# A change to a kernel

A Trainium2 kernel in raw Bass. Each change is traced through the code before it is run; then its result is given, and at the end why.

## The inputs

From the reference program:

~~~python
kernel_name = 'mk_hybrid_d1_jaxref_r8_73b810'
~~~

The reference program's inputs, by name, type and shape:

~~~text
L0_attn_a_x: float32 [8, 512, 128]
L0_attn_a_in_proj_w: float32 [4, 384, 128]
L0_attn_a_in_proj_b: float32 [4, 384]
L0_attn_a_out_proj_w: float32 [4, 128, 128]
L0_attn_a_out_proj_b: float32 [4, 128]
L0_attn_a_ffn1_w: float32 [4, 512, 128]
L0_attn_a_ffn1_b: float32 [4, 512]
L0_attn_a_ffn2_w: float32 [4, 128, 512]
L0_attn_a_ffn2_b: float32 [4, 128]
L0_attn_a_ln1_w: float32 [4, 128]
L0_attn_a_ln1_b: float32 [4, 128]
L0_attn_a_ln2_w: float32 [4, 128]
L0_attn_a_ln2_b: float32 [4, 128]
L0_attn_a_final_w: float32 [128]
L0_attn_a_final_b: float32 [128]
L0_attn_b_W_q: float32 [128, 128]
L0_attn_b_W_k: float32 [128, 128]
L0_attn_b_W_v: float32 [128, 128]
L0_attn_b_W_o: float32 [128, 128]
L0_ffn_centroids: float32 [8, 128]
L0_ffn_Wp: float32 [128, 128]
L0_ffn_bp: float32 [128]
L0_ffn_W1: float32 [8, 128, 512]
L0_ffn_b1: float32 [8, 512]
L0_ffn_W2: float32 [8, 512, 128]
L0_ffn_b2: float32 [8, 128]
~~~

## The kernel

This version passes the check below. Parts that the changes do not touch are left out, as marked.

~~~python
import math
from contextlib import ExitStack
import numpy as np
import concourse.bass as bass
from concourse import mybir
F32 = mybir.dt.float32
BF16 = mybir.dt.bfloat16
ALU = mybir.AluOpType
ACT = mybir.ActivationFunctionType
AX = mybir.AxisListType
P = 128
D = 128
T = 512
TT = T // P
JOBS = 8
H, HD = 16, 8
LAYERS = 4
FT = 4
E = 8
EPS = 1e-5
NEG = -3.0e38
NPART = 3
ROW_ALIBI = NPART * NPART * HD
N_ALIBI = 12
ROW_MAX = 96
ROWS = ROW_MAX + NPART
LOADS = NPART + NPART * NPART
PAIRS = H // 2
QUADS = H // 4
CPP = 5
CHUNKS = PAIRS * CPP
CPQ = 2 * CPP
HCOLS = 1280
SKEW = 2 * CPP
AP_QKV, AP_WO, AP_BV, AP_BO, AP_COL, AP_N = 0, 384, 512, 640, 768, 772
FP_W1, FP_W2, FP_B2, FP_COL, FP_N = 0, 512, 1024, 1152, 1158
BP_N = 6 * D
MP_C, MP_WP, MP_BP, MP_B1, MP_N = 0, 8, 136, 137, 137 + 32
def _plain(eng):
    eng.get_value_cache().nocache = True
def hybrid_kernel(nc, x, apack, fpack, final, bpack, mpack, b2e, w1e, w2e,
                  alibi, rope, out, part_scr):
    ctx = ExitStack()
    with ctx:
        def sb(name, shape, dt=F32):
            return ctx.enter_context(nc.sbuf_tensor(name, shape, dt))
        def sem(name):
            return ctx.enter_context(nc.semaphore(name))
# ... lines 49 to 52 left out
        mask_b = sb("mask_b", [P, P], BF16)
        half = sb("half", [P, TT])
        mhalf = sb("mhalf", [P, TT])
        ones = sb("ones", [P, P])
# ... lines 57 to 76 left out
        QS = [sb(f"QS{i}", [P, H, T], BF16) for i in range(2)]
        KS = [sb(f"KS{i}", [P, H, T], BF16) for i in range(2)]
        V = [sb(f"V{i}", [P, TT, H, HD + 1]) for i in range(3)]
        big = sb("big", [P, 12288])
        Pq = [big[:, n * 4 * HCOLS:(n + 1) * 4 * HCOLS].rearrange("p (h c) -> p h c", h=4) for n in range(2)]
        W1 = big[:, 0:4096].rearrange("p (e f) -> p e f", e=E)
        W2 = big[:, 4096:8192].rearrange("p (e f d) -> p e f d", e=E, f=FT)
        hT = [big[:, 8192 + 2048 * n:8192 + 2048 * (n + 1)].rearrange("p (f t) -> p f t", f=FT) for n in range(2)]
        mx = sb("mx", [P, H, 10])
        mneg = sb("mneg", [P, TT, H])
        mres = sb("mres", [P, TT, H])
        mparts = sb("mparts", [P, TT, P], BF16)
        mT = sb("mT", [NPART * H, T], BF16)
        spare = sb("spare", [P, 1])
        OT = sb("OT", [P, QUADS, T])
        rl = sb("rl", [P, H])
        attn = sb("attn", [P, TT, D])
        attnT = sb("attnT", [P, T])
        xload = resid[:].rearrange("p k (t d) -> p k t d", t=TT)
        xpT, sqT = qk[:, 0, :], qk[:, 1, :]
        cproj = sb("cproj", [P, E])
        cn = sb("cn", [P, 3, E])
        R = sb("R", [P, TT, E + 1])
# ... lines 100 to 105 left out
        bank = [ctx.enter_context(nc.psum_tensor(f"bank{i}", [P, T], F32)) for i in range(8)]
# ... lines 107 to 109 left out
        bankH, bankY = bank[0:4], bank[4:6]
        const_done = sem("const_done")
        const_zero = sem("const_zero")
        pv_clear = sem("pv_clear")
        load_const = sem("load_const")
        alibi_loaded = sem("alibi_loaded")
        alibi_cleared = sem("alibi_cleared")
        x_loaded = sem("x_loaded")
        xr_loaded = [sem(f"xr_loaded{n}") for n in range(2)]
        apack_loaded = sem("apack_loaded")
        fpack_loaded = sem("fpack_loaded")
        mw_loaded = sem("mw_loaded")
        bqs_ready = sem("bqs_ready")
        ln_step = sem("ln_step")
        rstd_ready = sem("rstd_ready")
        xn_ready = sem("xn_ready")
        xt_ready = sem("xt_ready")
        xnT_ready = sem("xnT_ready")
        init_step = sem("init_step")
# ... lines 129 to 138 left out
        p3_ready = sem("p3_ready")
        parts_stored = sem("parts_stored")
        stack_loaded = [sem(f"stack_loaded{g}") for g in range(QUADS)]
        a_ready = sem("a_ready")
# ... lines 143 to 157 left out
        o_ready = sem("o_ready")
        x_added = sem("x_added")
        h_ready = sem("h_ready")
        gelu_done = sem("gelu_done")
        y_ready = sem("y_ready")
        f_added = sem("f_added")
        eh_ready = sem("eh_ready")
        egelu_done = sem("egelu_done")
# ... lines 166 to 170 left out
        cproj_pow = sem("cproj_pow")
        cproj_ready = sem("cproj_ready")
        xp_ready = sem("xp_ready")
        xpT_ready = sem("xpT_ready")
# ... lines 175 to 182 left out
        out_ready = sem("out_ready")
# ... lines 184 to 186 left out
            def __init__(self, eng, s, n, each):
                self.eng, self.s, self.base, self.each, self.k = eng, s, n * each, each, 0
            def link(self, ins, wait=True):
                ins.then_inc(self.s, 1)
                self.k += 1
                assert self.k <= self.each
                if wait:
                    self.eng.wait_ge(self.s, self.base + self.k)
            def end(self):
                assert self.k == self.each, (self.k, self.each)
        def tiles(buf, J):
            if isinstance(J, int):
                return buf[:, J * TT:(J + 1) * TT, :]
            return buf[:, bass.ds(J * TT, TT), :]
        def tile1(buf, J, t):
            if isinstance(J, int):
                return buf[:, J * TT + t, :]
            return buf[:, bass.ds(J * TT + t, 1), :].rearrange("p a d -> p (a d)")
        A_CHUNKS = [[(0, 0, 3)], [(0, 0, 2), (0, 384, 0)], [(1, 0, 3)], [(1, 0, 2), (1, 384, 0)],
                    [(0, 0, 1), (1, 256, 1)]]
        B_CHUNKS = [[(0, 0, 0)], [(0, 0, 1), (0, 384, 3)], [(1, 0, 0)], [(1, 0, 1), (1, 384, 3)],
                    [(0, 0, 2), (1, 256, 2)]]
        KT_COL = [0, 512, 1024, 896]
        def iterations(base, job_a, job_b, extras):
            for i in range(-2, JOBS + 1):
                for pos in range(CHUNKS):
                    a_glob = (i + 1) * CHUNKS + pos + SKEW
                    ja, ca = divmod(a_glob, CHUNKS)
                    for what, rel, at in extras:
                        if at == (pos, 0) and 0 <= i + rel < JOBS:
                            what(base, i + rel)
                    if 0 <= ja < JOBS and job_a:
                        job_a(base, ja, ca)
                    if 0 <= i < JOBS and job_b:
                        job_b(base, i, pos)
                    for what, rel, at in extras:
                        if at == (pos, 1) and 0 <= i + rel < JOBS:
                            what(base, i + rel)
        ROPE_EACH = 4
        @block.tensor
        def _(pe):
            mm = nc.tensor.matmul
            def transposes(X, L):
                pe.wait_ge(xn_ready, L + 1)
                for t in range(TT):
                    last = nc.tensor.transpose(bankF[:, t * P:(t + 1) * P], xn[:, t, :], ident[:])
                last.then_inc(xt_ready, 1)
            def attention(base, X0, L0, rope_job):
                w = bp_sb if rope_job else ap_sb
                wq, wk, wv, wo = ([0, 256, 512, 640] if rope_job else [0, 128, 256, AP_WO])
                def xt(b, j):
                    if j >= 1:
                        pe.wait_ge(v_ready, b + j)
                    transposes(X0 + j, L0 + j)
                def project(b, j, k):
                    if k == 0:
                        pe.wait_ge(xnT_ready, X0 + j + 1)
                    else:
                        pe.wait_ge(qk_ready, 2 * (b + j) + 1)
                    mm(bankF[:], ap_sb[:, k * D:(k + 1) * D], xnT[:], start=True, stop=True).then_inc(proj_ready, 1)
                def project_rope(b, j, k):
                    if k == 0:
                        pe.wait_ge(xnT_ready, X0 + j + 1)
                    else:
                        pe.wait_ge(rproj_used, ROPE_EACH * j + k)
                    mm(bankF[:], bp_sb[:, k * D:(k + 1) * D], xnT[:], start=True, stop=True).then_inc(rproj_ready, 1)
                def project_v(b, j):
                    if rope_job:
                        pe.wait_ge(rproj_used, ROPE_EACH * (j + 1))
                        wv = bp_sb[:, 4 * D:5 * D]
                    else:
                        pe.wait_ge(qk_ready, 2 * (b + j) + 2)
                        wv = ap_sb[:, 2 * D:3 * D]
                    for t in range(TT):
                        last = mm(bankF[:, t * D:(t + 1) * D], xnT[:, t * P:(t + 1) * P], wv, start=True, stop=True)
                    last.then_inc(proj_ready, 1)
# ... lines 263 to 288 left out
                def pv(b, j, g):
                    pe.wait_ge(exp_done, CHUNKS * (b + j) + CPQ * (g + 1))
                    if g == 0:
                        pe.wait_ge(v_ready, b + j + 1)
                    if j > 0 or g > 0:
                        pe.wait_ge(ot_done, QUADS * (b + j) + g)
                    for kt in range(TT):
                        for h in range(4):
                            last = mm(bankPV[32 * h:32 * h + HD + 1, kt * P:T], V[j % 3][:, kt, 4 * g + h, :],
                                      Pq[g % 2][:, h, KT_COL[kt]:KT_COL[kt] + T - kt * P],
                                      start=(kt == 0), stop=(kt == TT - 1))
                    last.then_inc(pv_done, 1)
                def ot_transposes(b, j, t):
                    if t == 0:
                        pe.wait_ge(ot_done, QUADS * (b + j + 1))
                        if j + 1 < JOBS:
                            pe.wait_ge(mT_ready, b + j + 2)
                        else:
                            pe.wait_ge(x_added, 2 * (b + j) - 1)
                    else:
                        pe.wait_ge(norm_done, TT * (b + j) + t)
                    for g in range(QUADS):
                        last = nc.tensor.transpose(bankR[:, g * P:(g + 1) * P], OT[:, g, t * P:(t + 1) * P], ident[:])
                    last.then_inc(otT_ready, 1)
                def attn_transposes(b, j):
                    pe.wait_ge(norm_done, TT * (b + j + 1))
                    for t in range(TT):
                        last = nc.tensor.transpose(bankR[:, t * P:(t + 1) * P], attn[:, t, :], ident[:])
                    last.then_inc(attnT_made, 1)
                def out_project(b, j):
                    pe.wait_ge(attnT_ready, b + j + 1)
                    wo = bp_sb[:, 5 * D:6 * D] if rope_job else ap_sb[:, AP_WO:AP_WO + D]
                    for t in range(TT):
                        last = mm(bankR[:, t * D:(t + 1) * D], attnT[:, t * P:(t + 1) * P], wo, start=True, stop=True)
                    last.then_inc(o_ready, 1)
                def max_transposes(b, j):
                    pe.wait_ge(mparts_ready, b + j + 1)
                    if j >= 2:
                        pe.wait_ge(x_added, 2 * (b + j - 2) + 1)
                    elif j == 1:
                        pe.wait_ge(mT_ready, b + 1)
                    for t in range(TT):
                        last = nc.tensor.transpose(mT_ps[:, t * P:(t + 1) * P],
                                                   mparts[:, t, :], ident_b[:])
                    last.then_inc(mT_made, 1)
# ... lines 334 to 345 left out
            def hidden(xT, w1, f, banks_free, ready):
                banks_free()
                for ft in range(FT):
                    last = mm(bankH[ft][:], w1(ft), xT[:], start=True, stop=True).then_inc(ready, 1)
            def ffn(L):
                F0 = L * JOBS
                X0, L0 = 16 * L + JOBS, 16 * L + 2 * JOBS
                def xt(j):
                    if j >= 1:
                        pe.wait_ge(xnT_ready, X0 + j)
                    transposes(X0 + j, L0 + j)
                def up(j):
                    pe.wait_ge(xnT_ready, X0 + j + 1)
                    if j == 0:
                        pe.wait_ge(fpack_loaded, 16 * (L + 1))
                    if j >= 1:
                        pe.wait_ge(gelu_done, FT * (F0 + j))
                    for ft in range(FT):
                        mm(bankH[ft][:], fp_sb[:, FP_W1 + ft * P:FP_W1 + (ft + 1) * P], xnT[:],
                           start=True, stop=True).then_inc(h_ready, 1)
                def down(j):
                    pe.wait_ge(gelu_done, FT * (F0 + j + 1))
                    if j >= 2:
                        pe.wait_ge(f_added, 2 * (F0 + j - 1) - 1)
                    for t in range(TT):
                        for ft in range(FT):
                            last = mm(bankY[j % 2][:, t * D:(t + 1) * D], hT[j % 2][:, ft, t * P:(t + 1) * P],
                                      fp_sb[:, FP_W2 + ft * D:FP_W2 + (ft + 1) * D],
                                      start=(ft == 0), stop=(ft == FT - 1))
                    last.then_inc(y_ready, 1)
                xt(0)
                for j in range(JOBS):
                    up(j)
                    if j + 1 < JOBS:
                        xt(j + 1)
                    if j >= 1:
                        down(j - 1)
                down(JOBS - 1)
            def experts(round_, X0, L0):
                def xt(M):
                    pe.wait_ge(xnT_ready, X0 + M)
                    pe.wait_ge(xn_ready, L0 + M + 1)
                    for t in range(TT):
                        last = nc.tensor.transpose(bankF[:, t * P:(t + 1) * P], xn[:, t, :], ident[:])
                    last.then_inc(xt_ready, 1)
                def up(M, xT, e):
                    EI = M * E + e
                    pe.wait_ge(egelu_done, FT * EI)
                    for ft in range(FT):
                        mm(bankH[ft][:], W1[:, e, ft * P:(ft + 1) * P], xT[:],
                           start=True, stop=True).then_inc(eh_ready, 1)
                def down(M, e, first):
                    EI = M * E + e
                    pe.wait_ge(egelu_done, FT * (EI + 1))
                    if not (first and e < 2):
                        pe.wait_ge(ey_used, EI - 1)
                    for t in range(TT):
                        for ft in range(FT):
                            last = mm(bankY[e % 2][:, t * D:(t + 1) * D], hT[e % 2][:, ft, t * P:(t + 1) * P],
                                      W2[:, e, ft, :], start=(ft == 0), stop=(ft == FT - 1))
                    last.then_inc(ey_ready, 1)
                def route(M, xT):
                    pe.wait_ge(b2_added, M)
                    mm(bankR[:], mp_sb[:, MP_WP:MP_WP + D], xT[:], start=True, stop=True).then_inc(xp_ready, 1)
                def route2(M):
                    pe.wait_ge(xpT_ready, 2 * (M + 1))
                    for t in range(TT):
                        mm(bankR[:, t * 16:t * 16 + E], xpT[:, t * P:(t + 1) * P], cproj[:], start=True, stop=True)
                        last = mm(bankR[:, t * 16 + E:t * 16 + E + 1], sqT[:, t * P:(t + 1) * P], ones[:, 0:1],
                                  start=True, stop=True)
                    last.then_inc(r_ready, 1)
                def bias1(M, p):
                    pe.wait_ge(comb_ready, M + 1)
                    for t in range(TT):
                        last = nc.tensor.transpose(bankR[0:E, t * P:(t + 1) * P], comb[p][:, t, :], ident[:])
                    last.then_inc(combT_made, 1)
                def bias2(M):
                    pe.wait_ge(combT_ready, M + 1)
                    for t in range(TT):
                        last = mm(bankR[:, t * D:(t + 1) * D], combT[:, t * P:(t + 1) * P], b2_sb[:],
                                  start=True, stop=True)
                    last.then_inc(b2_ready, 1)
                if round_ == 0:
                    pe.wait_ge(c_step, 1)
                    pe.wait_ge(xn_ready, L0 + 1)
                    mm(bankR[:, 0:E], ones[:], cn[:, 0, :], start=True, stop=True).then_inc(c_made, 1)
                    pe.wait_ge(cproj_ready, 1)
                pe.wait_ge(mw_loaded, 32 * (round_ + 1))
                M0 = round_ * JOBS
                xt(M0)
                def job(M, p, first, last):
                    xT = [xnT, xnT2][p]
                    pe.wait_ge(xnT_ready, X0 + M + 1)
                    route(M, xT)
                    up(M, xT, 0)
                    route2(M)
                    up(M, xT, 1)
                    down(M, 0, first)
                    up(M, xT, 2)
                    down(M, 1, first)
                    bias1(M, p)
                    up(M, xT, 3)
                    bias2(M)
                    down(M, 2, first)
                    for e in range(4, E):
                        up(M, xT, e)
                        down(M, e - 1, first)
                        if e == 5 and not last:
                            xt(M + 1)
                    down(M, E - 1, first)
# ... lines 456 to 475 left out
        def _(act):
            A = nc.scalar.activation
            def evac_x(X, dst):
                act.wait_ge(xt_ready, X + 1)
                A(dst[:], bankF[:], ACT.Copy).then_inc(xnT_ready, 1)
            def attention(base, X0, rope_job):
                def xnt(b, j):
                    act.wait_ge(xt_ready, X0 + j + 1)
                    if rope_job:
                        A(xnT[:], bankF[:], ACT.Copy).then_inc(xnT_ready, 1)
                    else:
                        A(xnT[:], bankF[:], ACT.Identity, bias=ap_sb[:, AP_COL + 1:AP_COL + 2],
                          scale=ap_sb[:, AP_COL:AP_COL + 1]).then_inc(xnT_ready, 1)
                def evac_qk(b, j, k):
                    act.wait_ge(proj_ready, 3 * (b + j) + k + 1)
                    if k == 0:
                        act.wait_ge(p3_ready, 2 * (b + j))
                    if k == 0:
                        A(qk[:, 0, :], bankF[:], ACT.Identity, bias=bqs[:], scale=1.0 / math.sqrt(HD)).then_inc(qk_ready, 1)
                    else:
                        A(qk[:, 1, :], bankF[:], ACT.Identity,
                          bias=ap_sb[:, AP_COL + 3:AP_COL + 4]).then_inc(qk_ready, 1)
                def exps(b, j, c):
                    pair, k = divmod(c, CPP)
                    g = pair // 2
                    if c % CPQ == 0 and (j > 0 or g >= 2):
                        act.wait_ge(pv_done, QUADS * (b + j) + g - 1)
                    act.wait_ge(b_ready, CHUNKS * (b + j) + c + 1)
                    bk = bankB[(CHUNKS * j + c) % 3]
                    h0 = 2 * (pair % 2)
                    if k < 4:
                        dst = Pq[g % 2][:, h0 + k // 2, (k % 2) * T:(k % 2) * T + T]
                        src = bk[:]
                    else:
                        dst = Pq[g % 2][:, h0:h0 + 2, 2 * T:HCOLS]
                        src = bk[:].rearrange("p (h c) -> p h c", h=2)
                    A(dst, src, ACT.Exp).then_inc(exp_done, 1)
                def evac_ot(b, j, g):
                    act.wait_ge(pv_done, QUADS * (b + j) + g + 1)
                    if g == 0 and j > 0:
                        act.wait_ge(otT_ready, TT * (b + j))
                    A(OT[:, g, :], bankPV[:], ACT.Copy).then_inc(ot_done, 1)
                def evac_attn(b, j):
                    act.wait_ge(attnT_made, b + j + 1)
                    A(attnT[:], bankR[:], ACT.Copy).then_inc(attnT_ready, 1)
                extras = [(xnt, 2, (1, 1))]
                if not rope_job:
                    extras += [(lambda b, j, k=k: evac_qk(b, j, k), 2, (4 + 3 * k, 1)) for k in range(2)]
                extras += [(lambda b, j: evac_ot(b, j, 3), -1, (4, 1))]
                extras += [(lambda b, j, g=g: evac_ot(b, j, g), 0, (10 * g + 14, 1)) for g in range(3)]
                extras += [(evac_attn, -1, (16, 1))]
                iterations(base, None, exps, extras)
# ... lines 528 to 536 left out
                def ffn_x(j):
                    act.wait_ge(xt_ready, X0 + j + 1)
                    if j == 0:
                        act.wait_ge(fpack_loaded, 16 * (L + 1))
                    else:
                        act.wait_ge(h_ready, FT * (F0 + j))
                    A(xnT[:], bankF[:], ACT.Identity, bias=fp_sb[:, FP_COL + 1:FP_COL + 2],
                      scale=fp_sb[:, FP_COL:FP_COL + 1]).then_inc(xnT_ready, 1)
                def ffn_gelu(j):
                    if j >= 2:
                        act.wait_ge(y_ready, F0 + j - 1)
                    for ft in range(FT):
                        act.wait_ge(h_ready, FT * (F0 + j) + ft + 1)
                        A(hT[j % 2][:, ft, :], bankH[ft][:], ACT.Gelu,
                          bias=fp_sb[:, FP_COL + 2 + ft:FP_COL + 3 + ft]).then_inc(gelu_done, 1)
# ... lines 552 to 556 left out
            def experts(round_, X0):
                def job(M, p, first, last):
                    act.wait_ge(xp_ready, M + 1)
                    A(xpT, bankR[:], ACT.Identity, bias=mp_sb[:, MP_BP:MP_BP + 1]).then_inc(xpT_ready, 1)
                    A(sqT, bankR[:], ACT.Square, bias=mp_sb[:, MP_BP:MP_BP + 1]).then_inc(xpT_ready, 1)
                    for e in range(E):
                        EI = M * E + e
                        if not (first and e < 2):
                            act.wait_ge(ey_ready, EI - 1)
                        for ft in range(FT):
                            act.wait_ge(eh_ready, FT * EI + ft + 1)
                            A(hT[e % 2][:, ft, :], bankH[ft][:], ACT.Gelu,
                              bias=mp_sb[:, MP_B1 + e * FT + ft:MP_B1 + e * FT + ft + 1]).then_inc(egelu_done, 1)
                        if e == 2:
                            act.wait_ge(combT_made, M + 1)
                            A(combT[:], bankR[0:E, :], ACT.Copy).then_inc(combT_ready, 1)
                        if e == 5 and not last:
                            evac_x(X0 + M + 1, [xnT2, xnT][p])
                M0 = round_ * JOBS
# ... lines 576 to 588 left out
        def _(dve):
            v = nc.vector
            def ln_stats(n, J, src=None):
                ch = Chain(dve, ln_step, n, 3)
                rows = tiles(xs, J) if src is None else src
                for t in range(TT):
                    row = tile1(xs, J, t) if src is None else src[:, t, :]
                    last = v.bn_stats(stats[:, t, :], row)
                ch.link(last)
                v.tensor_copy(spare[:], half[:, 0:1])
                for t in range(TT):
                    last = v.bn_aggr(mv[:, t, :], stats[:, t, :])
                ch.link(last)
                ch.link(v.tensor_scalar(veps[:], mv[:, :, 1], EPS, None, ALU.add), wait=False)
                ch.end()
            def ln_apply(n, J, src=None, dst=None):
                dve.wait_ge(rstd_ready, n + 1)
                for t in range(TT):
                    row = tile1(xs, J, t) if src is None else src[:, t, :]
                    to = xn[:, t, :] if dst is None else dst[:, t, :]
                    last = v.tensor_scalar(to, row, mv[:, t, 0:1], rstd[:, t:t + 1], ALU.subtract, ALU.mult)
                last.then_inc(xn_ready, 1)
            def attention(base, X0, L0, j0_stream, rope_job):
                def lns(b, j):
                    ln_stats(L0 + j, j)
                def lna(b, j):
                    if j >= 1:
                        dve.wait_ge(xt_ready, X0 + j)
                    ln_apply(L0 + j, j)
                def split1(b, j, k):
                    dve.wait_ge(qk_ready, 2 * (b + j) + k + 1)
                    dve.wait_ge(parts_stored, 96 * (b + j))
                    v.tensor_copy(parts[:, k, 0, :], qk[:, k, :]).then_inc(p1_ready, 1)
                def split2(b, j, k):
                    dve.wait_ge(r1_ready, 2 * (b + j) + k + 1)
                    v.tensor_copy(parts[:, k, 1, :], resid[:, k, :]).then_inc(p2_ready, 1)
                def rotate(b, j, n):
                    k = n // 2
                    dve.wait_ge(rproj_ready, ROPE_EACH * j + n + 1)
                    if n % 2 == 0:
                        if k == 0:
                            dve.wait_ge(p3_ready, 2 * (b + j))
                        v.tensor_tensor(qk[:, k, :], bankF[:], rope_sb[:, 2 * k, :], ALU.mult).then_inc(rproj_used, 1)
                    else:
                        v.tensor_tensor(rtmp[:, k, :], bankF[:], rope_sb[:, 2 * k + 1, :],
                                        ALU.mult).then_inc(rproj_used, 1)
                        dve.wait_ge(rproj_used, ROPE_EACH * j + n + 1)
                        v.tensor_tensor(qk[:, k, :], qk[:, k, :], rtmp[:, k, :], ALU.add).then_inc(qk_ready, 1)
                        split1(b, j, k)
                def take_v(b, j):
                    dve.wait_ge(proj_ready, (96 + j + 1) if rope_job else 3 * (b + j) + 3)
                    dst = V[j % 3][:, :, :, 0:HD]
                    src = bankF[:].rearrange("p (t h d) -> p t h d", t=TT, h=H)
                    if j >= 3:
                        dve.wait_ge(pv_done, QUADS * (b + j - 2))
                    if rope_job:
                        v.tensor_copy(dst, src).then_inc(v_ready, 1)
                    else:
                        bias = ap_sb[:, AP_BV:AP_BV + D].rearrange("p (h d) -> p h d", h=H)
                        v.tensor_tensor(dst, src, bias.unsqueeze(1).broadcast_to([P, TT, H, HD]),
                                        ALU.add).then_inc(v_ready, 1)
                def maxima(b, j, c):
                    pair, k = divmod(c, CPP)
                    dve.wait_ge(a_ready, CHUNKS * (b + j) + c + 1)
                    bk = bankA[c % 2]
                    if k < 4:
                        h = 2 * pair + k // 2
                        dst = mx[:, h, 4 * (k % 2):4 * (k % 2) + 4]
                        src = bk[:].rearrange("p (n c) -> p n c", n=4)
                    else:
                        dst = mx[:, 2 * pair:2 * pair + 2, 8:10]
                        src = bk[:].rearrange("p (h n c) -> p h n c", h=2, n=2)
                    v.tensor_reduce(dst, src, axis=AX.X, op=ALU.max).then_inc(a_used, 1)
# ... lines 662 to 675 left out
                def evac_max(b, j):
                    dve.wait_ge(mT_made, b + j + 1)
                    if j >= 1:
                        dve.wait_ge(m_loaded, 48 * (b + j))
                    v.tensor_copy(mT[:], mT_ps[0:NPART * H, :]).then_inc(mT_ready, 1)
                def normalise(b, j, t):
                    dve.wait_ge(otT_ready, TT * (b + j) + t + 1)
                    heads = bankR[:].rearrange("p (h c) -> p h c", h=H)
                    ch = Chain(dve, norm_step, TT * (b + j) + t, 1)
                    ch.link(v.reciprocal(rl[:], heads[:, :, HD]))
                    ch.end()
                    if t == 0 and j > 0:
                        dve.wait_ge(attnT_made, b + j)
                    v.tensor_tensor(attn[:, t, :].rearrange("p (h d) -> p h d", h=H), heads[:, :, 0:HD],
                                    rl[:].unsqueeze(2).broadcast_to([P, H, HD]), ALU.mult).then_inc(norm_done, 1)
                def add_x(b, j):
                    dve.wait_ge(o_ready, b + j + 1)
                    rows = tiles(xs, j)
                    o = bankR[:].rearrange("p (t d) -> p t d", t=TT)
                    v.tensor_tensor(rows, rows, o, ALU.add).then_inc(x_added, 1)
                    dve.wait_ge(x_added, 2 * (b + j) + 1)
                    if rope_job:
                        v.tensor_copy(spare[:], half[:, 0:1]).then_inc(x_added, 1)
                    else:
                        bo = ap_sb[:, AP_BO:AP_BO + D].unsqueeze(1).broadcast_to([P, TT, D])
                        v.tensor_tensor(rows, rows, bo, ALU.add).then_inc(x_added, 1)
                extras = []
                if rope_job:
                    extras += [(lambda b, j, n=n: rotate(b, j, n), 2, (4 + 2 * n, 1)) for n in range(4)]
                    extras += [(lambda b, j: split2(b, j, 0), 2, (11, 1)), (take_v, 2, (13, 1)),
                               (lambda b, j: split2(b, j, 1), 2, (15, 1))]
                else:
# ... lines 708 to 716 left out
            def ffn(L):
                F0, X0, L0 = L * JOBS, 16 * L + JOBS, 16 * L + 2 * JOBS
                def ln(j):
                    ln_stats(L0 + j, j)
                    dve.wait_ge(xt_ready, X0 + j)
                    ln_apply(L0 + j, j)
                def add(j):
                    dve.wait_ge(y_ready, F0 + j + 1)
                    rows = tiles(xs, j)
                    y = bankY[j % 2][:].rearrange("p (t d) -> p t d", t=TT)
                    v.tensor_tensor(rows, rows, y, ALU.add).then_inc(f_added, 1)
                    dve.wait_ge(f_added, 2 * (F0 + j) + 1)
                    b2 = fp_sb[:, FP_B2:FP_B2 + D].unsqueeze(1).broadcast_to([P, TT, D])
                    v.tensor_tensor(rows, rows, b2, ALU.add).then_inc(f_added, 1)
                dve.wait_ge(x_added, 2 * (F0 + JOBS))
                dve.wait_ge(fpack_loaded, 16 * (L + 1))
                ln(0)
                for j in range(JOBS):
                    if j + 1 < JOBS:
                        ln(j + 1)
                    if j >= 1:
                        add(j - 1)
                add(JOBS - 1)
                dve.wait_ge(f_added, 2 * (F0 + JOBS))
            def experts(round_, X0, L0):
                ROUTE = 22
                cnb = cn[:, 2, :]
                def route(M, p):
# ... lines 745 to 748 left out
                    def b8(x):
                        return x.unsqueeze(2).broadcast_to([P, TT, E])
                    def row8(x):
                        return x.unsqueeze(1).broadcast_to([P, TT, E])
# ... lines 753 to 778 left out
                    def e88(x):
                        return x.rearrange("p t (e j) -> p t e j", e=E)
                    v.tensor_tensor(e88(lt), aj, ae, ALU.is_lt)
                    ch.link(v.tensor_tensor(e88(eq), aj, ae, ALU.is_equal))
                    trib = tri[:].rearrange("p e j -> p (e j)").unsqueeze(1).broadcast_to([P, TT, E * E])
                    ch.link(v.tensor_tensor(rk, eq, trib, ALU.mult))
                    ch.end()
                    return lt, eq, rk, sel, a, root, tt_, w, mn, ws
                def route2(M, p, vals):
                    lt, eq, rk, sel, a, root, tt_, w, mn, ws = vals
                    ch = Chain(dve, c_step, M, 11)
                    ch.base = ch.base + 4
                    def b8(x):
                        return x.unsqueeze(2).broadcast_to([P, TT, E])
                    ch.link(v.tensor_tensor(lt, lt, rk, ALU.add))
                    ch.link(v.tensor_reduce(sel, lt.rearrange("p t (e j) -> p t e j", e=E), axis=AX.X, op=ALU.add))
# ... lines 795 to 806 left out
                def ln(M, J):
                    ln_stats(L0 + M, J)
                    dve.wait_ge(xt_ready, X0 + M)
                    ln_apply(L0 + M, J)
                def job(M, J, p, last):
                    vals = route(M, p)
                    route2(M, p, vals)
                    for e in range(E):
                        EI = M * E + e
                        if e == 1:
                            dve.wait_ge(b2_ready, M + 1)
                            rows = tiles(xs, J)
                            v.tensor_tensor(rows, rows, bankR[:].rearrange("p (t d) -> p t d", t=TT),
                                            ALU.add).then_inc(b2_added, 1)
                            dve.wait_ge(b2_added, M + 1)
                        dve.wait_ge(ey_ready, EI + 1)
                        for t in range(TT):
                            row = tile1(xs, J, t)
                            ins = v.scalar_tensor_tensor(out=row, in0=bankY[e % 2][:, t * D:(t + 1) * D],
                                                         scalar=comb[p][:, t, e:e + 1], in1=row,
                                                         op0=ALU.mult, op1=ALU.add)
                        ins.then_inc(ey_used, 1)
                        dve.wait_ge(ey_used, EI + 1)
                        if e == 3 and not last:
                            ln(M + 1, J + 1)
                    if round_ == 1:
                        v.tensor_copy(spare[:], half[:, 0:1]).then_inc(out_ready, 1)
                M0 = round_ * JOBS
                ln(M0, 0)
                if round_ == 0:
                    n = [0]
                    def step(ins):
                        n[0] += 1
                        ins.then_inc(cproj_step, 1)
                        dve.wait_ge(cproj_step, n[0])
                    c = mp_sb[:, MP_C:MP_C + E]
# ... lines 843 to 848 left out
                    step(v.tensor_scalar(cn[:, 1, :], cn[:, 1, :], 1e-7, None, ALU.max))
                    step(v.reciprocal(cn[:, 1, :], cn[:, 1, :]))
                    step(v.tensor_scalar(cn[:, 1, :], cn[:, 1, :], 0.95, 1.0, ALU.mult, ALU.min))
                    step(v.tensor_tensor(cproj[:], c, cn[:, 1, :], ALU.mult))
                    step(v.tensor_tensor(cn[:, 2, :], cn[:, 2, :], cn[:, 1, :], ALU.mult))
                    step(v.tensor_tensor(cn[:, 2, :], cn[:, 2, :], cn[:, 1, :], ALU.mult))
                    step(v.tensor_scalar(cn[:, 2, :], cn[:, 2, :], 0.99, None, ALU.min))
                    ch.link(v.tensor_scalar(cn[:, 1, :], cn[:, 2, :], -1.0, 1.0, ALU.mult, ALU.add))
                    ch.link(v.tensor_copy(cn[:, 0, :], cn[:, 2, :]))
                    v.tensor_copy(spare[:], half[:, 0:1]).then_inc(cproj_ready, 1)
                job(M0, 0, 0, False)
                job(M0 + 1, 1, 1, False)
                with dve.Fori(0, 2) as it:
                    _plain(dve)
                    job(M0 + 2 + it * 2, 2 + it * 2, 0, False)
                    job(M0 + 3 + it * 2, 3 + it * 2, 1, False)
                job(M0 + 6, 6, 0, False)
                job(M0 + 7, 7, 1, True)
            v.memset(bankPV[:], 0.0).then_inc(pv_clear, 1)
            dve.wait_ge(const_done, 11)
            dve.wait_ge(load_const, 16 * 6)
            dve.wait_ge(x_loaded, 16)
            for j in range(JOBS):
                ln_stats(j, j)
                ln_apply(j, j, dst=tiles(xs, j))
                dve.wait_ge(xn_ready, j + 1)
            with dve.Fori(0, LAYERS) as L:
                _plain(dve)
                dve.wait_ge(apack_loaded, 16 * (L + 1))
                attention(L * JOBS, 16 * L, 16 * L + JOBS, 0, False)
                ffn(L)
            for j in range(JOBS):
                rows = tiles(xs, j)
                ln_stats(72 + j, j)
                ln_apply(72 + j, j, dst=rows)
                dve.wait_ge(xn_ready, 73 + j)
                ch = Chain(dve, fin_step, j, 3)
                fw = fin_sb[:, 0:D].unsqueeze(1).broadcast_to([P, TT, D])
                fb = fin_sb[:, D:2 * D].unsqueeze(1).broadcast_to([P, TT, D])
                ch.link(v.tensor_tensor(rows, rows, fw, ALU.mult))
                ch.link(v.tensor_tensor(rows, rows, fb, ALU.add))
# ... lines 890 to 893 left out
            attention(32, 72, 88, 0, True)
            dve.wait_ge(x_added, 80)
            experts(1, 72, 88)
        @block.gpsimd
        def _(pool):
# ... lines 899 to 912 left out
            g.affine_select(out=tri[:], in_=tri[:], compare_op=ALU.is_gt, fill=0.0, base=0,
                            pattern=[[1, E], [-1, E]], channel_multiplier=0).then_inc(const_done, 1)
            g.memset(half[:], 0.5).then_inc(const_done, 1)
            g.memset(mhalf[:], -0.5).then_inc(const_done, 1)
            g.memset(ones[:], 1.0).then_inc(const_done, 1)
# ... lines 918 to 934 left out
            def rsqrt(n, ex=None):
                pool.wait_ge(ln_step, 3 * n + 3)
                g.tensor_tensor(rstd[:], veps[:], mhalf[:], ALU.pow).then_inc(rstd_ready, 1)
            def attention(base, L0):
                def split(b, j, k):
                    n = 2 * (b + j) + k
                    pool.wait_ge(p1_ready, n + 1)
                    g.tensor_tensor(resid[:, k, :], qk[:, k, :], parts[:, k, 0, :], ALU.subtract).then_inc(r1_ready, 1)
                def split3(b, j, k):
                    n = 2 * (b + j) + k
                    pool.wait_ge(p2_ready, n + 1)
                    g.tensor_tensor(parts[:, k, 2, :], resid[:, k, :], parts[:, k, 1, :],
                                    ALU.subtract).then_inc(p3_ready, 1)
                extras = [(lambda b, j: split(b, j, 0), 2, (5, 1)), (lambda b, j: split(b, j, 1), 2, (8, 1)),
                          (lambda b, j: split3(b, j, 0), 2, (10, 1)), (lambda b, j: split3(b, j, 1), 2, (13, 1)),
                          (lambda b, j: rsqrt(L0 + j), 3, (36, 1))]
                rsqrt(L0)
                iterations(base, None, None, extras)
            def experts(round_, L0):
                def job(M, last):
                    pool.wait_ge(route_step, 22 * M + 2)
                    g.tensor_tensor(s4[:, 1, :], s4[:, 0, :], half[:], ALU.pow).then_inc(route_pow, 1)
                    pool.wait_ge(route_step, 22 * M + 20)
                    g.tensor_tensor(s8[:, 5, :, :], s8[:, 4, :, :],
                                    half[:].unsqueeze(2).broadcast_to([P, TT, E]), ALU.pow).then_inc(route_pow, 1)
                    if not last:
                        rsqrt(L0 + M + 1)
# ... lines 962 to 982 left out
            for j in range(JOBS):
                rsqrt(72 + j)
            pool.wait_ge(x_added, 2 * LAYERS * JOBS)
            for i in range(2):
                g.dma_start(QS[i][ROW_ALIBI:ROW_ALIBI + N_ALIBI, :, :], alibi[2]).then_inc(alibi_cleared, 16)
# ... lines 988 to 991 left out
        def _(sp):
            xv = x.rearrange("b (t p) d -> p (b t) d", p=P)
            ov = out.rearrange("b (t p) d -> p (b t) d", p=P)
            sp.dma_start(xs[:], xv).then_inc(x_loaded, 16)
            for dst, src in ((fin_sb, final), (bp_sb, bpack), (mp_sb, mpack), (b2_sb, b2e)):
                sp.dma_start(dst[:], src).then_inc(load_const, 16)
            sp.dma_start(rope_sb[:, 0:2, :], rope[:, 0:2, :]).then_inc(load_const, 16)
            sp.dma_start(rope_sb[:, 2:4, :], rope[:, 2:4, :]).then_inc(load_const, 16)
            def attention(base):
                def store(b, j):
                    for k in range(2):
                        sp.wait_ge(p3_ready, 2 * (b + j) + k + 1)
                        for a in range(NPART):
                            sp.dma_start(part_scr[j % 2, k, a], parts[:, k, a, :]).then_inc(parts_stored, 16)
                def load(b, j, q):
                    if q == 0:
                        sp.wait_ge(parts_stored, 96 * (b + j + 1))
                    if j >= 2:
                        sp.wait_ge(b_ready, CHUNKS * (b + j - 2) + CPQ * (q + 1))
                    for a in range(NPART):
                        for k, S in ((0, QS), (1, KS)):
                            src = part_scr[j % 2, k, a].rearrange("(d h) t -> d (h t)", d=HD)
                            src = src[:, q * 4 * T:(q + 1) * 4 * T]
                            if k == 0:
                                s3 = src.unsqueeze(0).broadcast_to([NPART, HD, 4 * T])
                                dst = S[j % 2][a * 24:(a + 1) * 24, 4 * q:4 * q + 4, :]
                                sp.dma_start(dst, s3).then_inc(stack_loaded[q], 16)
                            else:
                                for r in range(NPART):
                                    dst = S[j % 2][r * 24 + a * 8:r * 24 + a * 8 + 8, 4 * q:4 * q + 4, :]
                                    sp.dma_start(dst, src).then_inc(stack_loaded[q], 16)
                def load_max(b, j):
                    sp.wait_ge(mT_ready, b + j + 1)
                    for a in range(NPART):
                        sp.dma_start(QS[j % 2][ROW_MAX + a:ROW_MAX + a + 1, :, :],
                                     mT[a * H:(a + 1) * H, :]).then_inc(m_loaded, 16)
                extras = [(store, 2, (14, 1)), (lambda b, j: load(b, j, 0), 2, (15, 1)),
                          (lambda b, j: load(b, j, 1), 2, (20, 1)), (lambda b, j: load(b, j, 2), 2, (30, 1)),
                          (load_max, 1, (35, 1)), (lambda b, j: load(b, j, 3), 2, (39, 1))]
                iterations(base, None, None, extras)
            with sp.Fori(0, LAYERS) as L:
                _plain(sp)
                sp.wait_ge(x_added, 16 * L)
                sp.dma_start(ap_sb[:], apack[bass.ds(L, 1)].rearrange("a p n -> p (a n)")).then_inc(apack_loaded, 16)
                sp.wait_ge(f_added, 16 * L)
                sp.dma_start(fp_sb[:], fpack[bass.ds(L, 1)].rearrange("a p n -> p (a n)")).then_inc(fpack_loaded, 16)
                sp.wait_ge(alibi_loaded, 64)
                attention(L * JOBS)
            sp.wait_ge(x_added, 2 * LAYERS * JOBS)
            for j in range(JOBS):
                if j >= 2:
                    sp.wait_ge(fin_step, 3 * (j - 1))
                sp.dma_start(xload[:, j % 2, :, :], xv[:, j * TT:(j + 1) * TT, :]).then_inc(xr_loaded[j % 2], 16)
            def load_experts():
                sp.dma_start(big[:, 0:4096], w1e).then_inc(mw_loaded, 16)
                sp.dma_start(big[:, 4096:8192], w2e).then_inc(mw_loaded, 16)
            load_experts()
            sp.wait_ge(alibi_cleared, 32)
            attention(32)
            sp.wait_ge(x_added, 80)
            load_experts()
            for j in range(JOBS):
                sp.wait_ge(out_ready, j + 1)
                sp.dma_start(ov[:, j * TT:(j + 1) * TT, :], xs[:, j * TT:(j + 1) * TT, :]).then_inc(stored, 16)
            sp.wait_ge(stored, 16 * JOBS)
def constants():
    import ml_dtypes
    def split(a):
        p1 = a.astype(ml_dtypes.bfloat16).astype(np.float32)
        p2 = (a - p1).astype(ml_dtypes.bfloat16).astype(np.float32)
        return [p1, p2, (a - p1 - p2)]
    return split
def kernel(**inputs):
    import concourse.bacc as _bacc
    from concourse.bass_utils import run_bass_kernel_spmd as _run
    a = {k[3:] if k.startswith("L0_") else k: np.asarray(v) for k, v in inputs.items()}
    f = np.float32
    dh = np.arange(D).reshape(H, HD).T.reshape(-1)
    swap = (np.arange(D) ^ 1)[dh]
    def rep(v):
        return np.broadcast_to(v[..., None, :], (*v.shape[:-1], P, v.shape[-1]))
    wi = a["attn_a_in_proj_w"].reshape(LAYERS, 3, D, D)
    bi = a["attn_a_in_proj_b"].reshape(LAYERS, 3, D)
    T21 = (0, 2, 1)
    apack = np.concatenate([
        wi[:, 0][:, dh].transpose(T21), wi[:, 1][:, dh].transpose(T21), wi[:, 2].transpose(T21),
        a["attn_a_out_proj_w"].transpose(T21), rep(bi[:, 2]), rep(a["attn_a_out_proj_b"]),
        a["attn_a_ln1_w"][:, :, None], a["attn_a_ln1_b"][:, :, None],
        bi[:, 0][:, dh][:, :, None], bi[:, 1][:, dh][:, :, None]], axis=2)
    fpack = np.concatenate([
        a["attn_a_ffn1_w"].transpose(T21),
        a["attn_a_ffn2_w"].reshape(LAYERS, D, FT, P).transpose(0, 3, 2, 1).reshape(LAYERS, P, FT * D),
        rep(a["attn_a_ffn2_b"]), a["attn_a_ln2_w"][:, :, None], a["attn_a_ln2_b"][:, :, None],
        a["attn_a_ffn1_b"].reshape(LAYERS, FT, P).transpose(T21)], axis=2)
    final = np.concatenate([rep(a["attn_a_final_w"]), rep(a["attn_a_final_b"])], axis=1)
    wq, wk = a["attn_b_W_q"], a["attn_b_W_k"]
    bpack = np.concatenate([wq[dh].T, wq[swap].T, wk[dh].T, wk[swap].T, a["attn_b_W_v"].T, a["attn_b_W_o"].T], axis=1)
    mpack = np.concatenate([a["ffn_centroids"].T, a["ffn_Wp"], a["ffn_bp"][:, None],
                            a["ffn_b1"].reshape(E, FT, P).transpose(2, 0, 1).reshape(P, E * FT)], axis=1)
    w1e = a["ffn_W1"].transpose(1, 0, 2).reshape(P, E * T)
    w2e = a["ffn_W2"].reshape(E, FT, P, D).transpose(2, 0, 1, 3).reshape(P, E * FT * D)
    def part(v):
        return (v.view(np.uint32) & np.uint32(0xFFFF0000)).view(f)
    slopes = ((2.0 ** -0.5) ** np.arange(1, H + 1)).astype(f)
    s1 = part(slopes)
    s2 = part(slopes - s1)
    s3 = slopes - s1 - s2
    pos = np.arange(T)
    hi, lo = (pos // 8 * 8).astype(f), (pos % 8).astype(f)
    alibi = np.zeros((3, N_ALIBI, H, T), f)
    for n, s in enumerate((s1, s2, s3)):
        for m, p in enumerate((hi, lo)):
            r = 2 * n + m
            alibi[0, r], alibi[1, r] = s[:, None], p[None]
            alibi[0, 6 + r], alibi[1, 6 + r] = p[None], -s[:, None]
    at = np.minimum(pos, 255).astype(f)
    theta = (10000.0 ** (-2.0 * np.arange(HD // 2, dtype=f) / HD)).astype(f)
    ang = at[None, :] * theta[:, None]
    cos, sin = np.cos(ang).astype(f), np.sin(ang).astype(f)
    dim = np.repeat(np.arange(HD), H)
    C, S = cos[dim // 2], sin[dim // 2] * np.where(dim % 2 == 0, -1, 1)[:, None].astype(f)
    r8 = f(1.0 / math.sqrt(HD))
    rope = np.stack([C * r8, S * r8, C, S], axis=1).astype(f)
    arrays = dict(x=a["attn_a_x"], apack=apack, fpack=fpack, final=final, bpack=bpack, mpack=mpack,
                  b2e=a["ffn_b2"], w1e=w1e, w2e=w2e, alibi=alibi, rope=rope)
    arrays = {f"in_{k}": np.ascontiguousarray(v) for k, v in arrays.items()}
    nc = _bacc.Bacc("TRN2", target_bir_lowering=False, num_devices=1)
    args = [nc.dram_tensor(k, v.shape, F32, kind="ExternalInput").ap() for k, v in arrays.items()]
    out = nc.dram_tensor("out_x", [JOBS, T, D], F32, kind="ExternalOutput").ap()
    part_scr = nc.dram_tensor("part_scr", [2, 2, NPART, P, T], BF16, kind="Internal").ap()
# ... lines 1122 to 1125 left out
~~~

## The check

Each version is built for the chip and then run in the instruction-level simulator with its race detector on. The run must end, and the outputs must be finite and agree with the reference within bounds. A version can fail by a data race, a semaphore race, a deadlock, NaN or inf, wrong values, a read of memory that it has not written, or a refusal by the build. The simulator fills memory that was never written with NaN and refuses most reads of bytes that still belong to an earlier tile. The race detector takes semaphore waits and drains, with what follows from them, as order. Queue order serves between TensorE's matmuls and transposes, except in the row-tile case below; on another engine it does not order a compute instruction's write after an earlier compute instruction's read, whatever the distance. It also counts as data races, when nothing orders them, two engines on one PSUM bank and 32-partition quadrant, reads included; two matmuls from different row tiles of one tiling mode into one bank and quadrant; and two Pool instructions in which different Q7 cores both read or both write the same 16 partitions, the cores being counted from each operand's start partition. A wait on an engine's compute instruction covers its earlier compute instructions. Most reads of SBUF or PSUM bytes last written under another tensor's name are refused, padding included.

## Change 1, to the kernel above

~~~diff
--- before.py
+++ after.py
@@ -116,6 +116,8 @@
         alibi_cleared = sem("alibi_cleared")
         x_loaded = sem("x_loaded")
         xr_loaded = [sem(f"xr_loaded{n}") for n in range(2)]
+        apack_free = sem("apack_free")
+        fpack_free = sem("fpack_free")
         apack_loaded = sem("apack_loaded")
         fpack_loaded = sem("fpack_loaded")
         mw_loaded = sem("mw_loaded")
@@ -488,7 +490,7 @@
                           scale=ap_sb[:, AP_COL:AP_COL + 1]).then_inc(xnT_ready, 1)
                 def evac_qk(b, j, k):
                     act.wait_ge(proj_ready, 3 * (b + j) + k + 1)
-                    if k == 0:
+                    if k == 0 and j >= 1:
                         act.wait_ge(p3_ready, 2 * (b + j))
                     if k == 0:
                         A(qk[:, 0, :], bankF[:], ACT.Identity, bias=bqs[:], scale=1.0 / math.sqrt(HD)).then_inc(qk_ready, 1)
@@ -617,7 +619,8 @@
                     ln_apply(L0 + j, j)
                 def split1(b, j, k):
                     dve.wait_ge(qk_ready, 2 * (b + j) + k + 1)
-                    dve.wait_ge(parts_stored, 96 * (b + j))
+                    if j >= 1:
+                        dve.wait_ge(parts_stored, 96 * (b + j))
                     v.tensor_copy(parts[:, k, 0, :], qk[:, k, :]).then_inc(p1_ready, 1)
                 def split2(b, j, k):
                     dve.wait_ge(r1_ready, 2 * (b + j) + k + 1)
@@ -626,7 +629,7 @@
                     k = n // 2
                     dve.wait_ge(rproj_ready, ROPE_EACH * j + n + 1)
                     if n % 2 == 0:
-                        if k == 0:
+                        if k == 0 and j >= 1:
                             dve.wait_ge(p3_ready, 2 * (b + j))
                         v.tensor_tensor(qk[:, k, :], bankF[:], rope_sb[:, 2 * k, :], ALU.mult).then_inc(rproj_used, 1)
                     else:
@@ -868,6 +871,8 @@
             dve.wait_ge(const_done, 11)
             dve.wait_ge(load_const, 16 * 6)
             dve.wait_ge(x_loaded, 16)
+            v.tensor_copy(spare[:], half[:, 0:1]).then_inc(apack_free, 1)
+            v.tensor_copy(spare[:], half[:, 0:1]).then_inc(fpack_free, 1)
             for j in range(JOBS):
                 ln_stats(j, j)
                 ln_apply(j, j, dst=tiles(xs, j))
@@ -876,7 +881,10 @@
                 _plain(dve)
                 dve.wait_ge(apack_loaded, 16 * (L + 1))
                 attention(L * JOBS, 16 * L, 16 * L + JOBS, 0, False)
+                dve.wait_ge(x_added, 2 * JOBS * (L + 1))
+                v.tensor_copy(spare[:], half[:, 0:1]).then_inc(apack_free, 1)
                 ffn(L)
+                v.tensor_copy(spare[:], half[:, 0:1]).then_inc(fpack_free, 1)
             for j in range(JOBS):
                 rows = tiles(xs, j)
                 ln_stats(72 + j, j)
@@ -1031,9 +1039,9 @@
                 iterations(base, None, None, extras)
             with sp.Fori(0, LAYERS) as L:
                 _plain(sp)
-                sp.wait_ge(x_added, 16 * L)
+                sp.wait_ge(apack_free, L + 1)
                 sp.dma_start(ap_sb[:], apack[bass.ds(L, 1)].rearrange("a p n -> p (a n)")).then_inc(apack_loaded, 16)
-                sp.wait_ge(f_added, 16 * L)
+                sp.wait_ge(fpack_free, L + 1)
                 sp.dma_start(fp_sb[:], fpack[bass.ds(L, 1)].rearrange("a p n -> p (a n)")).then_inc(fpack_loaded, 16)
                 sp.wait_ge(alibi_loaded, 64)
                 attention(L * JOBS)
@@ -1054,13 +1062,6 @@
                 sp.wait_ge(out_ready, j + 1)
                 sp.dma_start(ov[:, j * TT:(j + 1) * TT, :], xs[:, j * TT:(j + 1) * TT, :]).then_inc(stored, 16)
             sp.wait_ge(stored, 16 * JOBS)
-def constants():
-    import ml_dtypes
-    def split(a):
-        p1 = a.astype(ml_dtypes.bfloat16).astype(np.float32)
-        p2 = (a - p1).astype(ml_dtypes.bfloat16).astype(np.float32)
-        return [p1, p2, (a - p1 - p2)]
-    return split
 def kernel(**inputs):
     import concourse.bacc as _bacc
     from concourse.bass_utils import run_bass_kernel_spmd as _run
~~~

### Trace

1. The hunks, in order.
 - Two semaphores, `apack_free` and `fpack_free`, are added.
 - `evac_qk` (ScalarE, writes `qk[:, 0, :]`) waits on `p3_ready` only for `j >= 1`.
 - `split1` (VectorE, writes `parts[:, k, 0, :]`) waits on `parts_stored` only for `j >= 1`.
 - `rotate` (VectorE, writes `qk`) waits on `p3_ready` only for `j >= 1`.
 - VectorE gains two copies of `half` into `spare` after its start-up waits, one increment on each new semaphore.
 - In the layer loop VectorE gains a wait on `x_added`, a copy with `apack_free`, and a copy with `fpack_free` after `ffn(L)`.
 - SP replaces `x_added, 16 * L` and `f_added, 16 * L` by `apack_free, L + 1` and `fpack_free, L + 1`, guarding the DMAs into `ap_sb` and `fp_sb`.
 - The module-level `constants()` goes.

2. Do the new counts reach what SP waits for? The start-up copies put both semaphores at 1. At L = 0 SP needs 1 and 1. After attention of layer 0, `apack_free` is 2; after `ffn(0)`, `fpack_free` is 2. At L = 1 SP needs 2 and 2. At L = 3 SP needs 4 and 4, which are the start-up increment plus those of layers 0, 1 and 2. The final values are 5 and 5, and nothing waits for the fifth. The counts agree on every trip.

3. Can the start-up increment wait on SP while SP waits on it? VectorE first passes `const_done, 11`, `load_const, 16 * 6` and `x_loaded, 16`. SP issues `xs`, then four loads in the `for dst, src` loop and two rope loads, all before its `Fori`. Six increments of 16 make 96. The `const_done` increments that are printed come from Pool set-up instructions with no wait on `apack_loaded` among the printed lines; part of that set-up is left out. No cycle shows at L = 0.

4. Can a later layer deadlock? SP at L = 1 stops at `apack_free, 2` after issuing all of `attention(0)`, its stores and loads included. VectorE therefore can finish attention 0, see `x_added` at 16 and increment. SP then issues the `apack` load and stops at `fpack_free, 2`. `ffn(0)` needs only `fpack_loaded` 16, given at L = 0. It ends, the copy increments, and SP goes on. VectorE's next stop, `apack_loaded, 32`, is already served. The same holds at L = 3. No cycle.

5. Is the new VectorE wait reachable? `2 * JOBS * (L + 1)` is 16, 32, 48, 64. `add_x` increments `x_added` twice per job, so 16 per layer, all by VectorE itself and all earlier in its queue. `ffn` then waits on `x_added, 2 * (F0 + JOBS)`, the same number. The wait is met.

6. Is `ap_sb` still free of readers when SP overwrites it? Formerly SP waited for `x_added` at 16L. Now VectorE waits for `x_added` at 16L, issues a copy, and SP waits on that copy. What 16L covered is still covered: the second add of job 7 reads the `AP_BO` columns on VectorE, it follows `o_ready` of job 7, and that follows `out_project`, the last TensorE reader of `AP_WO`. ScalarE's `evac_qk` and `xnt` for job 7 precede the same chain. The semaphore increment rides on an engine instruction, which the Trainium skill's PSUM page calls a completion signal, unlike one on a nop. The order is kept.

7. And `fp_sb`? `ffn` ends with `dve.wait_ge(f_added, 2 * (F0 + JOBS))`, and the copy follows. That is f_added 16(L+1), seen by SP at trip L+1 through `fpack_free, L + 2`. Every `add` follows `y_ready`, behind `down` and `gelu_done`. Closed by that wait.

8. Does `evac_qk` at j = 0 lose an order? Take layer 1, b = 8. The removed wait was `p3_ready` at 16, meaning Pool's `split` and `split3` for job 7 of layer 0 are done with `qk`. What remains: ScalarE waits `proj_ready, 25`, set by `project`, which needs `xnT_ready`, then `xt_ready`, then `xn_ready` of the new layer, which VectorE raises only after `f_added` 16 and thus `x_added` 16. `x_added` for job 7 comes from `o_ready`, from the normalised output, from `pv`, from the exponentials of job 7. Those scores use QS and KS, loaded by SP's `load`, which waits `parts_stored, 96 * (b + j + 1)` = 768; the stores before it waited for `p3_ready` up to 16. The link from `stack_loaded` into TensorE lies in `pass_a`/`pass_b`, which are left out; the scores' operands are loaded under no other printed semaphore. The change does not touch that link, so the removed wait is redundant on the printed chain.

9. Does `split1` at j = 0 lose one? It overwrites `parts[:, k, 0, :]`, which the stores of job 7 read. Those stores are complete at `parts_stored` 768, which SP waits for in `load(b, 7, 0)` before the loads feeding the scores. VectorE itself waited for `x_added`/`f_added` downstream of them. In layer 0 the removed wait was for 0. For `split2`, writing `parts[:, k, 1, :]`, the same chain covers Pool's reads and the stores. Within a layer j = 1 to 7 keep their waits.

10. `rotate` at j = 0, base 32: the removed value is `p3_ready` 64. Former readers of `qk` include Pool's splits of job 31, covered by `x_added` 64 as in step 8. `xpT` and `sqT` are views of `qk` too, used in experts round 0; the old `p3_ready` wait never covered them, so the change leaves that ordering as it was.

11. The added copies: operands. `half` is `[P, TT]` and `spare` `[P, 1]`, both SBUF float32, and `half[:, 0:1]` is Pool's memset under `const_done`, awaited. Nothing printed reads `spare`. Legal on VectorE.

12. Do two writes to `spare` collide? The loop copies are separated from `ln_stats` copies: before them stand waits on `x_added` and `f_added`, and after them `ch.link(last)` waits on a later VectorE instruction, covering the earlier ones. The start-up pair is different: two copies into `spare`, adjacent, with no wait between. It is a write after a write on one engine. The check's stated case is a write after an earlier read; `spare` is never read. The Trainium skill describes VectorE's queue as strict FIFO and says that the next operation does not start until the pipe empties, though an unheld one can start earlier, and its measured hazard is a read after a write. Both store the same value. This is the one place not closed outright by a semaphore; whether the detector counts it is a residual risk.

13. The other hunks. `constants()` sits at module level, its inner `split` is local, and no printed line calls it; the tail of `kernel` is left out. Two more semaphores, against about a hundred declared, stay below the 256 on the core, of which some are reserved. SP's later `x_added, 2 * LAYERS * JOBS` still stands before `xload` and the experts' weights.

14. The forecast is a pass. The riskiest new accesses are the refill of `ap_sb`, closed by `dve.wait_ge(x_added, 2 * JOBS * (L + 1))` ahead of the `apack_free` copy, and the unguarded `parts` write at j = 0, closed through `sp.wait_ge(parts_stored, 96 * (b + j + 1))`. The adjacent `spare` writes are the remaining doubt, and would be a data race if counted.

Verdict before the run: it passes the check (chance of passing: 78 in 100).

### Result

The version failed with a data race.

~~~text
RaceCondition: Single-core race (core 0)
WRITE(spare) without proper synchronization with prior op WRITE(spare) which is DVE instruction #2, but this WRITE is only synchronized with DVE instructions through #0.
Prior Instruction I-25907 : DVE TensorCopy wait:S[x_loaded]>=16 out=[dt.float32@spare_set:[[1, 128], [1, 1]]] in=[dt.float32@half_set:[[4, 128], [1, 1]]]  update:S[apack_free]++1
Current Instruction I-25908 : DVE TensorCopy out=[dt.float32@spare_set:[[1, 128], [1, 1]]] in=[dt.float32@half_set:[[4, 128], [1, 1]]]  update:S[fpack_free]++1
~~~

## Trying a fix

Step 12 found this: the start-up `apack_free` copy is I-25907, DVE instruction #2, and the adjacent `fpack_free` copy I-25908 writes `spare` while synchronized only through #0. A wait on `apack_free` between the two must supply the missing order.

~~~diff
--- before.py
+++ after.py
@@ -873,4 +873,5 @@
             dve.wait_ge(x_loaded, 16)
             v.tensor_copy(spare[:], half[:, 0:1]).then_inc(apack_free, 1)
+            dve.wait_ge(apack_free, 1)
             v.tensor_copy(spare[:], half[:, 0:1]).then_inc(fpack_free, 1)
             for j in range(JOBS):
~~~

The second copy now starts after the first has completed. The wait needs only the increment just issued by VectorE, so it cannot deadlock, and no count changes. The first `ln_stats` copy follows a `ln_step` wait that covers the second, and the two loop copies stand behind waits on `x_added` and `f_added`. The remaining risk is a hidden race over `qk` or `parts` at `j = 0`, whose ordering partly passes through left-out lines; it looks small. Chance of passing: 90 in 100.

The patched version passed the check.

The run confirms that the wait cures the fault and that no further race shows; the patched version was not run on a chip. The cause's "must supply" is too narrow: separate columns of a wider `spare` would also serve, since the two writes would share no bytes. The patch orders the two start-up copies and keeps the whole change; it alters no value that a printed line reads.

## Why change 1 failed

The check takes semaphore waits and drains as order and grants queue order between TensorE's matmuls and transposes, except in the row-tile case; this run applies that to a write after a write. Before the change the start-up pair did not exist, and waits such as `ch.link(last)` separated the older copies. A chip would not be harmed by this pair, by reasoning alone: both writes store 0.5, and no printed line reads the tile.

The trace in hindsight. Step 12 went wrong, and step 14 carried the error into the verdict. Step 12 found the exact pair but left it as a residual risk because "the check's stated case is a write after an earlier read; `spare` is never read" and "Both store the same value". It took an example for the bound of the rule. Equal values and unread bytes are no ordering, and the step itself had credited the waits around the `ln_stats` copies.

Step 13's "about a hundred" declared semaphores cannot be recounted from the printed lines; nothing in the result turns on it. Step 8's "the scores' operands are loaded under no other printed semaphore" is too wide: `load_max` fills rows of `QS` under `m_loaded`, and Pool fills the alibi rows under `alibi_loaded`. The step's conclusion rests on the `stack_loaded` loads and is not touched. The deciding sums of steps 2, 5, 8 and 9 hold: both new semaphores end at 5, `x_added` gains 16 per layer, `p3_ready` stands at 16 and `parts_stored` at 768. The patched version leaves them as they were.

To carry over. When a change adds VectorE copies into a scratch tile only to raise semaphores, check that two such copies into the same bytes have a semaphore wait or a drain between them, or go to separate columns. This checker counts the overlapping writes as a race even when the values are equal and no printed line reads them.
